# A change to a kernel

A Trainium2 kernel in Tile for eight cores. Each change is traced through the code before it is run; then its result is given, and at the end why.

## The inputs

From the reference program:

~~~python
kernel_name = 'mk_flamingo_gated_d1_seqx_r4_073d47'
~~~

The reference program's inputs, by name, type and shape, before any split over the cores:

~~~text
x: bfloat16 [32, 128, 256]
ctx_1024: bfloat16 [32, 128, 256]
g_xattn: bfloat16 [1]
g_ffn: bfloat16 [1]
L0_xattn_igate_w: bfloat16 [8, 768]
L0_xattn_igate_b: bfloat16 [8]
L0_xattn_fgate_w: bfloat16 [8, 768]
L0_xattn_fgate_b: bfloat16 [8]
L0_xattn_ln_scale: bfloat16 [256]
L0_ffn_wg: bfloat16 [256, 8]
L0_ffn_w1: bfloat16 [8, 256, 1024]
L0_ffn_b1: bfloat16 [8, 1024]
L0_ffn_w2: bfloat16 [8, 1024, 256]
L0_ffn_b2: bfloat16 [8, 256]
~~~

## The kernel

This version passes the check below. Parts that the changes do not touch are left out, as marked.

~~~python
import numpy as np
from concourse import mybir
import concourse.bass as bass
F32 = mybir.dt.float32
BF16 = mybir.dt.bfloat16
U32 = mybir.dt.uint32
I32 = mybir.dt.int32
ALU = mybir.AluOpType
ACT = mybir.ActivationFunctionType
AX = mybir.AxisListType
ET = mybir.EngineType
NB = 4
S = 128
D = 256
NH = 8
DH = 32
E = 8
H = 1024
HC = 8
C = 96
# ... lines 21 to 28 left out
def kernel(tc, ins, outs):
    nc = tc.nc
    x, ctx = ins["x"], ins["ctx_1024"]
    out = outs[0]
    w1, b1, w2, b2 = ins["L0_ffn_w1"], ins["L0_ffn_b1"], ins["L0_ffn_w2"], ins["L0_ffn_b2"]
    wg = ins["L0_ffn_wg"]
    with (
        tc.sbuf_pool(name="const", bufs=1) as cp,
        tc.sbuf_pool(name="work", bufs=2) as wp,
        tc.psum_pool(name="psum", bufs=8) as pp,
        tc.manual_schedule(engines={ET.PE, ET.Activation, ET.DVE, ET.Pool, ET.SP}),
    ):
# ... lines 41 to 67 stand in the diff
            b = cp.tile([128, HC, D], BF16, name=f"w2_{e}")
            nc.sync.dma_start(out=a[:], in_=w1[e].rearrange("(c p) h -> p c h", p=128))
            nc.sync.dma_start(out=b[:], in_=w2[e].rearrange("(c p) d -> p c d", p=128))
            w1_sb.append(a)
            w2_sb.append(b)
        def warm(n, cols=512):
            wt = one([128, 512], F32, "wt")
            for _ in range(n):
                nc.tensor.matmul(wt[:, 0:cols], lhsT=ones_b[:], rhs=ones_w[:, 0:cols], start=True, stop=True)
        ident = cp.tile([128, 128], BF16, name="ident")
        ident_f = cp.tile([128, 128], F32, name="ident_f")
        ones_b = cp.tile([128, 128], BF16, name="ones_b")
# ... lines 80 to 82 left out
        wpad = cp.tile([128, 7, NB, 64], BF16, name="wpad")
        a_st = cp.tile([128, 128], BF16, name="a_st")
        m_st = cp.tile([128, 128], BF16, name="m_st")
        zeros_f = cp.tile([32, 128], F32, name="zeros_f")
        mean_b = cp.tile([128, 128], BF16, name="mean_b")
        eps5 = cp.tile([128, 1], F32, name="eps5")
# ... lines 89 to 96 stand in the diff
        nc.vector.memset(wpad[:], 0.0)
        nc.vector.memset(eps5[:], 1e-5)
        nc.vector.memset(lnq[:], float(-0.5 * np.log(DH)))
        nc.vector.memset(brow[:], 0.0)
        nc.gpsimd.affine_select(out=ident[:], in_=ident[:], compare_op=ALU.not_equal, fill=1.0,
                                base=0, pattern=[[-1, 128]], channel_multiplier=1)
        nc.gpsimd.tensor_copy(ident_f[:], ident[:])
        nc.gpsimd.affine_select(out=maskT[:], in_=maskT[:], compare_op=ALU.is_ge, fill=MASKED,
                                base=0, pattern=[[1, 128]], channel_multiplier=-1)
        nc.gpsimd.memset(a_st[:], 0.0)
        nc.gpsimd.memset(m_st[:], 0.0)
        nc.gpsimd.memset(zeros_f[:], 0.0)
        sel = cp.tile([128, 32], BF16, name="sel")
        nc.gpsimd.tensor_add(sel[:], ident[:, 0:32], ident[:, 32:64])
        nsel = cp.tile([128, 32], BF16, name="nsel")
        nc.gpsimd.tensor_scalar_mul(nsel[:], sel[:], -1.0)
# ... lines 113 to 119 stand in the diff
        kT = [cp.tile([128, 2, 2, S], BF16, name=f"kT{g}") for g in range(2)]
# ... lines 121 to 147 stand in the diff
            brow[0:1, :].rearrange("p (k b h) -> p k b h", k=2, b=NB),
# ... lines 149 to 171 stand in the diff
                for n, c in enumerate((2, 3, 4, 5)):
# ... lines 173 to 178 stand in the diff
                pair = [one([128, 4, S], F32, "qk") for _ in range(2)]
                tiles += pair
                for i in range(2):
                    for c in range(2):
                        for j2 in range(2):
                            r0 = 32 * (2 * jj + j2)
                            o = pair[j2][:, 2 * i + c, :]
                            nc.tensor.matmul(o, lhsT=kT[g][r0:r0 + 32, c, i, :], rhs=xT[g][r0:r0 + 32, c, i, :],
                                             start=True, stop=False)
                            nc.tensor.matmul(o, lhsT=kT[g][r0:r0 + 32, c, i, :], rhs=nmu[g][r0:r0 + 32, i, :],
                                             start=False, stop=True)
                yield tiles
# ... lines 191 to 234 stand in the diff
        lt_tab = cp.tile([128, 8, 8], F32, name="lt_tab")
        nc.gpsimd.affine_select(out=ustrict[:], in_=ones_b[:], compare_op=ALU.is_gt, fill=0.0,
                                base=0, pattern=[[1, 128]], channel_multiplier=-1)
        nc.gpsimd.iota(iota1[:], pattern=[[1, C]], base=1, channel_multiplier=0,
                       allow_small_or_imprecise_dtypes=True)
        nc.gpsimd.iota(iota8[:], pattern=[[1, E]], base=0, channel_multiplier=0,
                       allow_small_or_imprecise_dtypes=True)
        nc.gpsimd.memset(mhalf[:], -0.5)
# ... lines 243 to 269 stand in the diff
            L = one([128, 4, S], F32, "L")
            nc.tensor.matmul(L[:], lhsT=ident[:], rhs=maskT[:].unsqueeze(1).to_broadcast([128, 4, S]),
# ... lines 272 to 287 stand in the diff
        x2 = cp.tile([128, NB, D], F32, name="x2")
        x2n = cp.tile([128, NB, D], BF16, name="x2n")
        m12 = cp.tile([128, NB, 3, E], BF16, name="m12")
        gk = cp.tile([128, NB, 2], F32, name="gk")
        posm = cp.tile([128, NB, E], BF16, name="posm")
        pos = cp.tile([128, NB, 2, E], F32, name="pos")
        P = [cp.tile([128, 2, E, C], BF16, name=f"P{g}") for g in range(2)]
        xg = [cp.tile([128, 2, E, C], BF16, name=f"xg{g}") for g in range(2)]
        def rstd_pool(mv, name):
            ve = wp.tile([128, 2], F32, name=name + "_ve")
            nc.gpsimd.tensor_scalar_add(ve[:], mv[:, :, 1], 1e-5)
            r = wp.tile([128, 2], F32, name=name)
            nc.gpsimd.tensor_tensor(out=r[:], in0=ve[:], in1=mhalf[:], op=ALU.pow)
            return r
        def rstd_act(mv, name):
            ve = wp.tile([128, 2], F32, name=name + "_ve")
            nc.scalar.activation(ve[:], mv[:, :, 1], ACT.Ln, bias=eps5[:])
            r = wp.tile([128, 2], F32, name=name)
            nc.scalar.activation(r[:], ve[:], ACT.Exp, scale=-0.5)
            return r
        def weigh(g, qks, cT):
            for j in range(4):
                nc.vector.tensor_tensor(out=cT[:, :, j].rearrange("p b c s -> p b (c s)"),
                                        in0=qks[j][:].rearrange("p (b c) s -> p b (c s)", b=2),
                                        in1=dT[g][:, :, j].rearrange("p b c s -> p b (c s)"), op=ALU.mult)
        def weigh_batch(g, i, qks, cT):
            for j in range(4):
                nc.vector.tensor_tensor(out=cT[:, i, j], in0=qks[j][:, 2 * i:2 * i + 2, :], in1=dT[g][:, i, j],
                                        op=ALU.mult)
        def value(g, i, cT):
            hv = one([128, NH, DH + 1], F32, "hv")
            for h in range(NH):
                nc.tensor.matmul(hv[:, h, :], lhsT=cT[:, i, h % 4, h // 4, :], rhs=vaug[:, 2 * g + i, h, :],
                                 start=(h == 0), stop=(h == 7))
            return hv
        def values(g, cT):
            hvs = []
            nr = wp.tile([128, 2, NH, 1], F32, name="nr")
            for i in range(2):
                hvs.append(value(g, i, cT))
                nc.vector.tensor_copy(nr[:, i, :, 0], hvs[i][:, :, DH])
            nc.vector.scalar_tensor_tensor(out=nr[:], in0=nr[:], scalar=-1.0, in1=nr[:], op0=ALU.mult, op1=ALU.max)
            return hvs, nr
        def normalize(g, hvs, nr):
            nc.vector.scalar_tensor_tensor(out=nr[:, :, :, 0], in0=nr[:, :, :, 0], scalar=1e-6,
                                           in1=en[:, 2 * g:2 * g + 2, :], op0=ALU.add, op1=ALU.max)
            nc.vector.reciprocal(nr[:], nr[:])
            hn = wp.tile([128, 2, NH, DH], F32, name="hn")
            for i in range(2):
                nc.vector.tensor_tensor(out=hn[:, i], in0=hvs[i][:, :, 0:DH],
                                        in1=nr[:, i].to_broadcast([128, NH, DH]), op=ALU.mult)
            return hn[:].rearrange("p b h d -> p b (h d)")
        def stats(src, name):
            mv = wp.tile([128, 2, 2], F32, name=name)
            sts = []
            for i in range(2):
                st = wp.tile([128, 6], F32, name=name + "_st")
                nc.vector.bn_stats(st[:], src(i))
                sts.append(st)
            for i in range(2):
                nc.vector.bn_aggr(mv[:, i, :], sts[i][:])
            return mv
        def scaled(hnf, mv):
            t = wp.tile([128, 2, D], F32, name="t")
            for i in range(2):
                nc.vector.scalar_tensor_tensor(out=t[:, i, :], in0=hnf[:, i, :], scalar=mv[:, i, 0:1], in1=lnsg[:],
                                               op0=ALU.subtract, op1=ALU.mult)
            return t
        def residual(g, t, r):
            for i in range(2):
                nc.vector.scalar_tensor_tensor(out=x2[:, 2 * g + i, :], in0=t[:, i, :], scalar=r[:, i:i + 1],
# ... lines 359 to 368 stand in the diff
            x2T = wp.tile([128, 2, 2, 2, 128], BF16, name="x2T")
            for n in range(2):
                xT_ps = one([128, 2, 2, 128], BF16, "xT_ps")
# ... lines 372 to 382 stand in the diff
                for n, (a, b) in enumerate(((0, 0), (0, 1), (1, 0))):
                    for c in range(2):
                        nc.tensor.matmul(lg[:, i, :], lhsT=x2T[:, a, i, c, :], rhs=wgh[:, b, c, :],
                                         start=(n == 0 and c == 0), stop=(n == 2 and c == 1))
            return lg
        def choose(g, lg):
            top = wp.tile([128, 2, 8], F32, name="top")
            idx = wp.tile([128, 2, 8], U32, name="idx")
            for i in range(2):
# ... lines 392 to 419 stand in the diff
            nc.tensor.matmul(pr[:], lhsT=ustrict[:], rhs=mg, start=True, stop=False)
            nc.tensor.matmul(pr[:, 1], lhsT=ones_b[:], rhs=mg[:, 0], start=False, stop=(g == 0))
            if g == 1:
                for n in range(2):
                    nc.tensor.matmul(pr[:, :, 0:2, :], lhsT=ones_b[:],
                                     rhs=m12[:, n:n + 1, 0:2, :].to_broadcast([128, 2, 2, E]),
                                     start=False, stop=(n == 1))
            nc.vector.scalar_tensor_tensor(out=posm[:, 2 * g:2 * g + 2, :], in0=pr[:, :, 2, :], scalar=1.0,
                                           in1=mg[:, :, 2, :], op0=ALU.add, op1=ALU.mult)
# ... lines 429 to 441 stand in the diff
            nc.gpsimd.tensor_tensor(out=dl[:], in0=dl[:], in1=r3[:], op=ALU.mult)
            th = wp.tile([128, 2], F32, name="th")
            nc.scalar.activation(th[:], dl[:], ACT.Tanh, scale=0.5)
# ... lines 445 to 526 stand in the diff
        hTs = {}
        def up(g, e):
            hT = wp.tile([128, HC, C], BF16, tag="hT", name="hT")
            hTs[(g, e)] = hT
            for hf in range(2):
                hps = one([128, 4, C], F32, "hps")
                for k in range(4):
                    hc = hf * 4 + k
                    for c in range(2):
                        nc.tensor.matmul(hps[:, k, :], lhsT=w1_sb[e][:, c, hc * 128:(hc + 1) * 128],
                                         rhs=xg[g][:, c, e, :], start=(c == 0), stop=(c == 1))
                if hf == 1 and (g == 1 or e in (0, 6, 7)):
                    hb = wp.tile([128, 4, C], F32, name="hb")
                    nc.vector.tensor_tensor(
                        out=hb[:], in0=hps[:],
                        in1=b1T[:, e * HC + 4:e * HC + 8].unsqueeze(2).to_broadcast([128, 4, C]), op=ALU.add)
                    nc.scalar.activation(hT[:, 4:8, :], hb[:], ACT.Gelu)
                else:
                    for k in range(4):
                        hc = hf * 4 + k
                        nc.scalar.activation(hT[:, hc, :], hps[:, k, :], ACT.Gelu,
                                             bias=b1T[:, e * HC + hc:e * HC + hc + 1])
        def down(g, e, halves=(0, 1)):
            hT = hTs[(g, e)]
            yp = one([128, len(halves), C], F32, "yp")
            for n, f in enumerate(halves):
# ... lines 553 to 556 left out
            nc.vector.tensor_tensor(out=yT[g][:, h0:h0 + n, e * C:(e + 1) * C], in0=yp[:],
                                    in1=b1T[:, 64 + 2 * e + h0:64 + 2 * e + h0 + n].unsqueeze(2).to_broadcast([128, n, C]),
                                    op=ALU.add)
        def back(g, ks):
            yb = one([128, len(ks), 2, 128], BF16, "yb")
            for n, k in enumerate(ks):
                for f in range(2):
                    nc.tensor.transpose(yb[:, n, f, :], yT[g][:, f, k * 128:(k + 1) * 128], ident[:])
# ... lines 565 to 567 left out
        def leftovers():
            flag = nc.values_load(over[0:1, 0:1], engines=[ET.PE, ET.Activation, ET.DVE, ET.SP, ET.Pool],
                                  min_val=0, max_val=1, skip_runtime_bounds_check_because="the flag is the result of a comparison")
            bank = one([128, 512], F32, "acc")
            accs[0] = bank[:].rearrange("p (i d) -> p i d", i=2)
            with tc.If(flag != 0, preferred_fallthrough_block=False):
                go = cp.tile([128, NB, E], F32, name="go")
                for g in range(2):
                    nc.vector.scalar_tensor_tensor(out=go[:, 2 * g:2 * g + 2], in0=posm[:, 2 * g:2 * g + 2, :],
                                                   scalar=float(C), in1=Gs[g][:], op0=ALU.is_gt, op1=ALU.mult)
                xo = cp.tile([128, 2, NB, 128], BF16, tag="big2", name="xo")
                for c in range(2):
                    for b in range(NB):
                        nc.tensor.matmul(bank[:, b * 128:(b + 1) * 128], lhsT=x2n[:, b, c * 128:(c + 1) * 128],
                                         rhs=ident[:], start=True, stop=True)
                    nc.vector.tensor_copy(xo[:, c], bank[:].rearrange("p (b s) -> p b s", b=NB))
                w1o = cp.tile([128, 2, H], BF16, tag="big3", name="w1o")
                w2o = cp.tile([128, HC, D], BF16, tag="big4", name="w2o")
                b1o = cp.tile([128, HC], F32, name="b1o")
                b2o = cp.tile([128, D], BF16, name="b2o")
                g1o = cp.tile([128, NB, 1], F32, name="g1o")
                ho = [cp.tile([128, 4, NB, 128], BF16, tag=f"big{n}", name=f"ho{n}") for n in range(2)]
                with tc.For_i(0, E, 1) as e:
                    nc.sync.dma_start(out=w1o[:], in_=w1[bass.ds(e, 1)].rearrange("o (c p) h -> p (o c) h", p=128))
                    nc.sync.dma_start(out=w2o[:], in_=w2[bass.ds(e, 1)].rearrange("o (c p) d -> p (o c) d", p=128))
                    nc.vector.tensor_copy(b1o[:], b1T[:, bass.ds(e * HC, HC)])
                    nc.sync.dma_start(out=b2o[:], in_=b2[bass.ds(e, 1)].rearrange("o d -> (o d)").partition_broadcast(128))
                    nc.vector.tensor_copy(g1o[:], go[:, :, bass.ds(e, 1)])
                    for hc in range(HC):
                        ho_ps = bank[:].rearrange("p (b s) -> p b s", b=NB)
# ... lines 598 to 610 left out
        def counts():
# ... lines 612 to 626 left out
            with tc.collective(replica_groups=GROUPS, shared_outs=[cnt_all[:]], sems=1) as cc:
                (recv,) = cc.sems
                inc = cc.remote_dma_broadcast_einops(cnt_all[:], cnt[:], remote_sem=recv, repeat="R p f -> S p R f")
# ... lines 630 to 644 left out
        def gates(g, off):
            kp = wp.tile([128, 2, 2, E], F32, name="kp")
            nc.gpsimd.tensor_tensor(out=kp[:], in0=pos[:, 2 * g:2 * g + 2],
                                    in1=off[:, 0:1, :].rearrange("p o (k e) -> p o k e", k=2).to_broadcast([128, 2, 2, E]),
                                    op=ALU.add)
            nc.gpsimd.tensor_scalar(kp[:], kp[:], CAP, None, ALU.is_lt)
            nc.gpsimd.tensor_tensor(out=kp[:], in0=kp[:], in1=m12[:, 2 * g:2 * g + 2, 0:2, :], op=ALU.mult)
            nc.gpsimd.tensor_tensor(out=kp[:], in0=kp[:],
                                    in1=gk[:, 2 * g:2 * g + 2, :].unsqueeze(3).to_broadcast([128, 2, 2, E]),
                                    op=ALU.mult)
            nc.gpsimd.tensor_tensor(out=Gs[g][:], in0=kp[:, :, 0, :], in1=kp[:, :, 1, :], op=ALU.add)
        def gated(g, i):
            if True:
                nc.vector.tensor_tensor(out=Gp[g][:, i], in0=P[g][:, i],
                                        in1=Gs[g][:, i, :].unsqueeze(2).to_broadcast([128, E, C]), op=ALU.mult)
        def turn(g):
            for i in range(2):
                pT_ps = one([128, K6, 128], BF16, "pT_ps")
                for k in range(K6):
                    nc.tensor.transpose(pT_ps[:, k, :],
                                        Gp[g][:, i].rearrange("p e c -> p (e c)")[:, k * 128:(k + 1) * 128], ident[:])
                nc.vector.tensor_copy(pgT[g][:, i], pT_ps[:])
                yield
        fin = [cp.tile([128, 2, D], BF16, name=f"fin{g}") for g in range(2)]
        fin_all = [cp.tile([128, 8, 2, D], BF16, name=f"fin_all{g}") for g in range(2)]
        def combine(g, k):
            if k == 0 and g == 1:
                accs[1] = one([128, 2, D], F32, "acc")[:]
# ... lines 673 to 675 left out
        def finish_group(g, pieces):
            fa_ = fin_all[g]
            w = 2 // pieces
            with tc.collective(replica_groups=GROUPS, shared_outs=[fa_[:]], sems=pieces) as cc:
                incs = []
                for n in range(pieces):
                    sl = slice(n * w, (n + 1) * w)
                    nc.vector.tensor_tensor(out=fin[g][:, sl], in0=accs[g][:, sl], in1=x2[:, 2 * g + n * w:2 * g + (n + 1) * w, :],
                                            op=ALU.add)
                    incs.append(cc.remote_dma_broadcast_einops(
                        fa_[:, :, sl].rearrange("p r i d -> p r (i d)"), fin[g][:, sl].rearrange("p i d -> p (i d)"),
                        remote_sem=cc.sems[n], repeat="R p f -> S p R f"))
                for n in range(pieces):
                    sl = slice(n * w, (n + 1) * w)
                    cc.wait_inc(cc.sems[n], incs[n], acquire=[fa_[:, :, sl]])
                    for i in range(n * w, (n + 1) * w):
                        nc.sync.dma_start(out=out[:, :, :].rearrange("(r b) s d -> b s r d", b=NB)[2 * g + i],
                                          in_=fa_[:, :, i, :])
        offs = []
        def side():
            weigh(1, qks1, cT[1])
            yield
            yield
            yield
            hv1, nr1 = values(1, cT[1])
            hnf = normalize(1, hv1, nr1)
            yield
            mv = stats(lambda i: hnf[:, i, :], "mv2")
            r = rstd_pool(mv, "r2")
            yield
            t = scaled(hnf, mv)
            residual(1, t, r)
            yield
            high(2)
            high(3)
            yield
            low(2)
            low(3)
            yield
            yield
            x2T = x2_turn(1)
            mv3 = stats(lambda i: x2[:, 2 + i, :], "mv3")
            r3 = rstd_pool(mv3, "r3")
            yield
            lg = logits(1, x2T)
            top = choose(1, lg)
# ... lines 722 to 749 stand in the diff
                back(0, (2, 3))
            next(s1, None)
            down(0, e)
            next(s1, None)
        up(1, 0)
# ... lines 755 to 757 left out
        for e in range(E):
# ... lines 759 to 766 left out
            if e == 3:
                next(t0)
                next(t0)
# ... lines 770 to 774 left out
            if e == 5:
                next(t1)
                next(t1)
# ... lines 778 to 793 left out
~~~

## The check

Each version is built for the chip and then run in the instruction-level simulator with its race detector on. The run must end, and the outputs must be finite and agree with the reference within bounds. A version can fail by a data race, a semaphore race, a deadlock, NaN or inf, wrong values, a read of memory that it has not written, or a refusal by the build. The simulator fills memory that was never written with NaN and refuses most reads of bytes that still belong to an earlier tile. Tile gives a tile its slot at its first write; tiles of one tag take their slots in the order in which the code first writes them, while other ready work may be reordered; a deadlock over slots is found when the kernel is built.

## Change 1, to the kernel above

~~~diff
--- before.py
+++ after.py
@@ -41,27 +41,28 @@
         def one(shape, dtype, name):
             return pp.tile(shape, dtype, tag="bank", name=name)
         x_sb = [cp.tile([128, 2, D], BF16, name=f"x_sb{g}") for g in range(2)]
-        c_sb = [cp.tile([128, 2, D], BF16, name=f"c_sb{g}") for g in range(2)]
+        c_all = cp.tile([128, NB, D], BF16, name="c_all")
+        c_sb = [c_all[:, 2 * g:2 * g + 2] for g in range(2)]
         gw_nat = cp.tile([16, 3 * D], BF16, name="gw_nat")
         gb_nat = cp.tile([1, 2, NH], BF16, name="gb_nat")
-        for g in range(2):
-            nc.sync.dma_start(out=x_sb[g][:], in_=x[2 * g:2 * g + 2].rearrange("b s d -> s b d"))
-            nc.scalar.dma_start(out=c_sb[g][:], in_=ctx[2 * g:2 * g + 2].rearrange("b s d -> s b d"))
-        nc.sync.dma_start(out=gw_nat[0:8, :], in_=ins["L0_xattn_igate_w"][:, :])
-        nc.sync.dma_start(out=gw_nat[8:16, :], in_=ins["L0_xattn_fgate_w"][:, :])
-        nc.scalar.preload_act_table_set("natural_log_exp_and_others")
         lns_b = cp.tile([128, D], BF16, name="lns_b")
         g_b = cp.tile([128, 2], BF16, name="g_b")
         wg_sb = cp.tile([128, 2, E], BF16, name="wg_sb")
         b12_nat = cp.tile([80, 128], BF16, name="b12_nat")
+        nc.sync.dma_start(out=x_sb[0][:], in_=x[0:2].rearrange("b s d -> s b d"))
+        nc.scalar.dma_start(out=c_all[:], in_=ctx[:, :, :].rearrange("b s d -> s b d"))
+        nc.sync.dma_start(out=x_sb[1][:], in_=x[2:4].rearrange("b s d -> s b d"))
+        nc.scalar.dma_start(out=gw_nat[0:8, :], in_=ins["L0_xattn_igate_w"][:, :])
+        nc.sync.dma_start(out=gw_nat[8:16, :], in_=ins["L0_xattn_fgate_w"][:, :])
+        nc.scalar.preload_act_table_set("natural_log_exp_and_others")
         nc.sync.dma_start(out=gb_nat[:, 0, :], in_=ins["L0_xattn_igate_b"][:].unsqueeze(0))
         nc.sync.dma_start(out=gb_nat[:, 1, :], in_=ins["L0_xattn_fgate_b"][:].unsqueeze(0))
+        nc.sync.dma_start(out=wg_sb[:], in_=wg.rearrange("(c p) e -> p c e", p=128))
+        nc.sync.dma_start(out=b12_nat[0:64, :], in_=b1.rearrange("e (c p) -> (e c) p", p=128))
+        nc.sync.dma_start(out=b12_nat[64:80, :], in_=b2.rearrange("e (c p) -> (e c) p", p=128))
         nc.sync.dma_start(out=g_b[:, 0:1], in_=ins["g_xattn"][:].partition_broadcast(128))
         nc.sync.dma_start(out=g_b[:, 1:2], in_=ins["g_ffn"][:].partition_broadcast(128))
         nc.sync.dma_start(out=lns_b[:], in_=ins["L0_xattn_ln_scale"][:].partition_broadcast(128))
-        nc.sync.dma_start(out=wg_sb[:], in_=wg.rearrange("(c p) e -> p c e", p=128))
-        nc.sync.dma_start(out=b12_nat[0:64, :], in_=b1.rearrange("e (c p) -> (e c) p", p=128))
-        nc.sync.dma_start(out=b12_nat[64:80, :], in_=b2.rearrange("e (c p) -> (e c) p", p=128))
         w1_sb, w2_sb = [], []
         for e in range(E):
             a = cp.tile([128, 2, H], BF16, name=f"w1_{e}")
@@ -89,8 +90,8 @@
         lnq = cp.tile([128, 1], F32, name="lnq")
         brow = cp.tile([128, 64], BF16, name="brow")
         vaug = cp.tile([128, NB, NH, DH + 1], BF16, name="vaug")
+        nc.vector.memset(ones_b[:], 1.0)
         nc.vector.memset(ident[:], 0.0)
-        nc.vector.memset(ones_b[:], 1.0)
         nc.vector.memset(ones_w[:], 0.0)
         nc.vector.memset(maskT[:], 0.0)
         nc.vector.memset(mean_b[:], -1.0 / D)
@@ -113,7 +114,7 @@
         nc.gpsimd.memset(vaug[:, :, :, DH:DH + 1], 1.0)
         for g in range(2):
             nc.gpsimd.tensor_copy(vaug[:, 2 * g:2 * g + 2, :, 0:DH],
-                                  c_sb[g][:].rearrange("p b (h d) -> p b h d", h=NH))
+                                  c_sb[g].rearrange("p b (h d) -> p b h d", h=NH))
         warm(4)
         mv1 = cp.tile([128, NB, 2], F32, name="mv1")
         xT = [cp.tile([128, 2, 2, S], BF16, name=f"xT{g}") for g in range(2)]
@@ -121,27 +122,33 @@
         nmu = [cp.tile([128, 2, S], BF16, name=f"nmu{g}") for g in range(2)]
         tps = [[one([128, 2, 2, S], BF16, f"tp{g}{n}") for n in range(2)] for g in range(2)]
         gwT_ps = one([128, 6, 16], BF16, "gwT_ps")
-        for g in range(2):
-            for n, src in enumerate((x_sb[g], c_sb[g])):
-                for i in range(2):
-                    for c in range(2):
-                        nc.tensor.transpose(tps[g][n][:, c, i, :], src[:, i, c * 128:(c + 1) * 128], ident[:])
+        for g, n in ((0, 0), (0, 1), (1, 1), (1, 0)):
+            src = (x_sb[g], c_sb[g])[n]
+            for i in range(2):
+                for c in range(2):
+                    nc.tensor.transpose(tps[g][n][:, c, i, :], src[:, i, c * 128:(c + 1) * 128], ident[:])
         for c in range(6):
             nc.tensor.transpose(gwT_ps[:, c, :], gw_nat[:, c * 128:(c + 1) * 128], ident[0:16, 0:16])
         sts = [cp.tile([128, 6], F32, name=f"st1_{b}") for b in range(NB)]
-        for b in range(NB):
+        for b in range(3):
             nc.vector.bn_stats(sts[b][:], x_sb[b // 2][:, b % 2, :])
-        for b in range(NB):
-            nc.vector.bn_aggr(mv1[:, b, :], sts[b][:])
         nc.scalar.copy(xT[0][:], tps[0][0][:])
         nc.vector.tensor_copy(kT[0][:], tps[0][1][:])
+        nc.vector.tensor_copy(kT[1][:], tps[1][1][:])
         nc.scalar.copy(xT[1][:], tps[1][0][:])
-        nc.scalar.copy(kT[1][:], tps[1][1][:])
+        nc.vector.bn_stats(sts[3][:], x_sb[1][:, 1, :])
         for b in range(NB):
             nc.vector.tensor_copy(
                 wpad[:, 0:6, b, :].rearrange("p c (k j) -> p c k j", k=2)[:, :, :, b * 8:b * 8 + 8],
                 gwT_ps[:].rearrange("p c (k j) -> p c k j", k=2))
+        for b in range(NB):
+            nc.vector.bn_aggr(mv1[:, b, :], sts[b][:])
         nc.vector.tensor_tensor(out=wpad[:, 6], in0=wpad[:, 0], in1=wpad[:, 1], op=ALU.add)
+        mu_ps = [one([128, 2, S], F32, f"mu_ps{g}") for g in range(2)]
+        for g in range(2):
+            for c in range(2):
+                nc.tensor.matmul(mu_ps[g][:], lhsT=mean_b[:], rhs=xT[g][:, c], start=(c == 0), stop=(c == 1))
+            nc.scalar.copy(nmu[g][:], mu_ps[g][:])
         lnve = cp.tile([128, NB], F32, name="lnve")
         nc.scalar.activation(lnve[:], mv1[:, :, 1], ACT.Ln, bias=eps5[:])
         nc.gpsimd.tensor_copy(
@@ -149,23 +156,9 @@
             gb_nat[:].unsqueeze(2).to_broadcast([1, 2, NB, NH]))
         lnve_b = cp.tile([128, 2, NB, NH], F32, name="lnve_b")
         nc.gpsimd.tensor_copy(lnve_b[:], lnve[:].unsqueeze(1).unsqueeze(3).to_broadcast([128, 2, NB, NH]))
-        mu_ps = [one([128, 2, S], F32, f"mu_ps{g}") for g in range(2)]
-        for g in range(2):
-            for c in range(2):
-                nc.tensor.matmul(mu_ps[g][:], lhsT=mean_b[:], rhs=xT[g][:, c], start=(c == 0), stop=(c == 1))
-            nc.scalar.copy(nmu[g][:], mu_ps[g][:])
         lr_ps = one([64, S], F32, "lr_ps")
         gkv_ps = one([64, S], F32, "gkv_ps")
         gq_ps = one([64, S], F32, "gq_ps")
-        nc.tensor.matmul(lr_ps[:], lhsT=lnve_b[:].rearrange("p k b h -> p (k b h)"), rhs=ident_f[:],
-                         start=True, stop=True)
-        rrow = wp.tile([64, S], F32, name="rrow")
-        nc.scalar.activation(rrow[:], lr_ps[:], ACT.Exp, scale=-0.5)
-        for c in (0, 1, 6):
-            for b in range(NB):
-                src = xT[b // 2][:, c, b % 2, :] if c < 2 else nmu[b // 2][:, b % 2, :]
-                nc.tensor.matmul(gq_ps[:], lhsT=wpad[:, c, b, :], rhs=src,
-                                 start=(b == 0 and c == 0), stop=(b == 3 and c == 6))
         for g in range(2):
             for i in range(2):
                 b = 2 * g + i
@@ -173,6 +166,19 @@
                     nc.tensor.matmul(gkv_ps[:], lhsT=wpad[:, c, b, :], rhs=kT[g][:, c % 2, i, :],
                                      start=(b == 0 and n == 0), stop=False)
         nc.tensor.matmul(gkv_ps[:], lhsT=brow[:], rhs=ones_b[:], start=False, stop=True)
+        for c in (0, 1):
+            for b in range(NB):
+                nc.tensor.matmul(gq_ps[:], lhsT=wpad[:, c, b, :], rhs=xT[b // 2][:, c, b % 2, :],
+                                 start=(b == 0 and c == 0), stop=False)
+        nc.tensor.matmul(lr_ps[:], lhsT=lnve_b[:].rearrange("p k b h -> p (k b h)"), rhs=ident_f[:],
+                         start=True, stop=True)
+        for b in range(NB):
+            nc.tensor.matmul(gq_ps[:], lhsT=wpad[:, 6, b, :], rhs=nmu[b // 2][:, b % 2, :],
+                             start=False, stop=(b == 3))
+        rrow = wp.tile([64, S], F32, name="rrow")
+        nc.scalar.activation(rrow[:], lr_ps[:], ACT.Exp, scale=-0.5)
+        lrh = wp.tile([32, S], F32, name="lrh")
+        nc.scalar.copy(lrh[:], lr_ps[0:32, :])
         def scores(g):
             tiles = []
             for jj in range(2):
@@ -191,44 +197,60 @@
         sc0 = scores(0)
         next(sc0)
         qks0 = next(sc0)
-        warm(10)
+        wgf = cp.tile([128, 2, E], F32, name="wgf")
+        ones_f = cp.tile([128, 128], F32, name="ones_f")
+        nc.gpsimd.memset(ones_f[:], 1.0 / D)
+        nc.gpsimd.tensor_copy(wgf[:], wg_sb[:])
+        wgc = cp.tile([128, 2, E], F32, name="wgc")
+        wgh = cp.tile([128, 2, 2, E], BF16, name="wgh")
+        b1T = cp.tile([128, 80], F32, name="b1T")
+        wgm = one([128, E], F32, "wgm")
+        for c in range(2):
+            nc.tensor.matmul(wgm[:], lhsT=ones_f[:], rhs=wgf[:, c, :], start=(c == 0), stop=(c == 1))
+        b1T_ps = one([128, 80], BF16, "b1T_ps")
+        nc.tensor.transpose(b1T_ps[:], b12_nat[:], ident[0:80, 0:80])
         tg = cp.tile([128, 2], F32, name="tg")
         tgh = cp.tile([128, 2], F32, name="tgh")
         lnsg = cp.tile([128, D], F32, name="lnsg")
+        gt = wp.tile([64, S], F32, name="gt")
+        nc.vector.tensor_tensor(out=gt[:], in0=gq_ps[:], in1=rrow[:], op=ALU.mult)
+        nc.vector.tensor_tensor(out=gt[:], in0=gkv_ps[:], in1=gt[:], op=ALU.add)
+        fa = wp.tile([32, S], F32, name="fa")
+        fm = wp.tile([32, S], F32, name="fm")
+        nc.scalar.activation(fa[:], gt[32:64, :], ACT.Abs)
+        nc.scalar.activation(fa[:], fa[:], ACT.Exp, scale=-1.0)
+        nc.scalar.activation(fa[:], fa[:], ACT.Ln, bias=1.0)
         nc.scalar.activation(tg[:], g_b[:], ACT.Exp, scale=2.0)
+        nc.vector.tensor_scalar(fm[:], gt[32:64, :], 0.0, None, ALU.min)
+        nc.vector.tensor_tensor(out=wgc[:], in0=wgf[:], in1=wgm[:].unsqueeze(1).to_broadcast([128, 2, E]),
+                                op=ALU.subtract)
+        nc.vector.tensor_copy(b1T[:], b1T_ps[:])
+        ncs = wp.tile([32, S], F32, name="ncs")
+        nc.vector.tensor_tensor_scan(out=ncs[:], data0=fa[:], data1=fm[:], initial=0.0,
+                                     op0=ALU.add, op1=ALU.subtract)
+        na = wp.tile([32, S], F32, name="na")
+        nc.vector.scalar_tensor_tensor(out=na[:], in0=ncs[:], scalar=-1.0, in1=gt[0:32, :],
+                                       op0=ALU.mult, op1=ALU.subtract)
+        nc.scalar.copy(a_st[0:32, :], na[:])
+        nc.gpsimd.tensor_tensor(out=a_st[32:64, :], in0=na[:], in1=a_st[0:32, :], op=ALU.subtract)
+        nm = wp.tile([32, S], F32, name="nm")
+        nc.vector.tensor_tensor_scan(out=nm[:], data0=na[:], data1=zeros_f[:], initial=3.0e38,
+                                     op0=ALU.min, op1=ALU.add)
+        mr = wp.tile([32, S], F32, name="mr")
+        nc.vector.scalar_tensor_tensor(out=mr[:], in0=lrh[:], scalar=-0.5, in1=nm[:],
+                                       op0=ALU.mult, op1=ALU.add)
+        nc.vector.tensor_copy(m_st[0:32, :], mr[:])
+        nd = wp.tile([32, S], F32, name="nd")
+        nc.vector.tensor_tensor(out=m_st[32:64, :], in0=mr[:], in1=m_st[0:32, :], op=ALU.subtract)
+        nc.vector.tensor_tensor(out=nd[:], in0=nm[:], in1=ncs[:], op=ALU.add)
         nc.gpsimd.tensor_scalar_add(tg[:], tg[:], 1.0)
         nc.vector.reciprocal(tg[:], tg[:])
         nc.gpsimd.tensor_scalar(tg[:], tg[:], -2.0, 1.0, ALU.mult, ALU.add)
         nc.gpsimd.tensor_scalar_mul(lnsg[:], lns_b[:], tg[:, 0:1])
         nc.gpsimd.tensor_scalar_mul(tgh[:, 0:1], tg[:, 1:2], 0.5)
         nc.gpsimd.tensor_scalar_mul(tgh[:, 1:2], tg[:, 1:2], -0.5)
-        gt = wp.tile([64, S], F32, name="gt")
-        nc.vector.tensor_tensor(out=gt[:], in0=gq_ps[:], in1=rrow[:], op=ALU.mult)
-        nc.vector.tensor_tensor(out=gt[:], in0=gkv_ps[:], in1=gt[:], op=ALU.add)
-        fa = wp.tile([32, S], F32, name="fa")
-        nc.scalar.activation(fa[:], gt[32:64, :], ACT.Abs)
-        nc.scalar.activation(fa[:], fa[:], ACT.Exp, scale=-1.0)
-        nc.scalar.activation(fa[:], fa[:], ACT.Ln, bias=1.0)
-        lf = wp.tile([32, S], F32, name="lf")
-        nc.vector.scalar_tensor_tensor(out=lf[:], in0=gt[32:64, :], scalar=0.0, in1=fa[:],
-                                       op0=ALU.min, op1=ALU.subtract)
-        cs = wp.tile([32, S], F32, name="cs")
-        nc.vector.tensor_tensor_scan(out=cs[:], data0=lf[:], data1=zeros_f[:], initial=0.0,
-                                     op0=ALU.add, op1=ALU.add)
-        na = wp.tile([32, S], F32, name="na")
-        nc.vector.tensor_tensor(out=na[:], in0=cs[:], in1=gt[0:32, :], op=ALU.subtract)
-        nm = wp.tile([32, S], F32, name="nm")
-        nc.vector.tensor_tensor_scan(out=nm[:], data0=na[:], data1=zeros_f[:], initial=3.0e38,
-                                     op0=ALU.min, op1=ALU.add)
-        nc.vector.tensor_copy(a_st[0:32, :], na[:])
-        mr = wp.tile([32, S], F32, name="mr")
-        nc.vector.scalar_tensor_tensor(out=mr[:], in0=lr_ps[0:32, :], scalar=-0.5, in1=nm[:],
-                                       op0=ALU.mult, op1=ALU.add)
-        nc.vector.tensor_tensor(out=a_st[32:64, :], in0=na[:], in1=a_st[0:32, :], op=ALU.subtract)
-        nc.vector.tensor_copy(m_st[0:32, :], mr[:])
-        nd = wp.tile([32, S], F32, name="nd")
-        nc.vector.tensor_tensor(out=m_st[32:64, :], in0=mr[:], in1=m_st[0:32, :], op=ALU.subtract)
-        nc.vector.tensor_tensor(out=nd[:], in0=nm[:], in1=cs[:], op=ALU.subtract)
+        nc.gpsimd.tensor_copy(wgh[:, 0], wgc[:])
+        nc.gpsimd.tensor_tensor(out=wgh[:, 1], in0=wgc[:], in1=wgh[:, 0], op=ALU.subtract)
         iota1 = cp.tile([128, C], BF16, name="iota1")
         iota8 = cp.tile([128, E], F32, name="iota8")
         mhalf = cp.tile([128, 2], F32, name="mhalf")
@@ -243,27 +265,6 @@
         nc.gpsimd.memset(lt_tab[:], 1.0)
         nc.gpsimd.affine_select(out=lt_tab[:], in_=lt_tab[:], compare_op=ALU.is_gt, fill=0.0,
                                 base=0, pattern=[[1, 8], [-1, 8]], channel_multiplier=0)
-        wgf = cp.tile([128, 2, E], F32, name="wgf")
-        ones_f = cp.tile([128, 128], F32, name="ones_f")
-        nc.gpsimd.memset(ones_f[:], 1.0 / D)
-        nc.gpsimd.tensor_copy(wgf[:], wg_sb[:])
-        wgc = cp.tile([128, 2, E], F32, name="wgc")
-        wgh = cp.tile([128, 2, 2, E], BF16, name="wgh")
-        b1T = cp.tile([128, 80], F32, name="b1T")
-        def router_weights_mm():
-            wgm = one([128, E], F32, "wgm")
-            for c in range(2):
-                nc.tensor.matmul(wgm[:], lhsT=ones_f[:], rhs=wgf[:, c, :], start=(c == 0), stop=(c == 1))
-            b1T_ps = one([128, 80], BF16, "b1T_ps")
-            nc.tensor.transpose(b1T_ps[:], b12_nat[:], ident[0:80, 0:80])
-            return wgm, b1T_ps
-        def router_weights(tiles):
-            wgm, b1T_ps = tiles
-            nc.vector.tensor_tensor(out=wgc[:], in0=wgf[:], in1=wgm[:].unsqueeze(1).to_broadcast([128, 2, E]),
-                                    op=ALU.subtract)
-            nc.gpsimd.tensor_copy(wgh[:, 0], wgc[:])
-            nc.gpsimd.tensor_tensor(out=wgh[:, 1], in0=wgc[:], in1=wgh[:, 0], op=ALU.subtract)
-            nc.vector.tensor_copy(b1T[:], b1T_ps[:])
         dT = [cp.tile([128, 2, 4, 2, S], BF16, tag=f"big{g}", name=f"dT{g}") for g in range(2)]
         en = cp.tile([128, NB, NH], F32, name="en")
         def mask():
@@ -272,16 +273,20 @@
                              start=True, stop=False)
             return L
         def decay(g, i, jj, L, act=True):
+            decay_a(g, i, jj, L)
+            decay_m(g, i, jj, L)
+            if act:
+                decay_exp(g, i, jj, L)
+        def decay_a(g, i, jj, L):
             k0 = 16 * g + 8 * i
             cols = nsel[:, k0:k0 + 8].rearrange("p (c j) -> p j c", c=2)[:, 2 * jj:2 * jj + 2, :]
             nc.tensor.matmul(L[:].rearrange("p (j c) s -> p j c s", j=2), lhsT=a_st[:],
                              rhs=cols.unsqueeze(3).to_broadcast([128, 2, 2, S]), start=False, stop=False)
+        def decay_m(g, i, jj, L):
             for n in range(4):
-                k = k0 + 4 * (n % 2) + 2 * jj + n // 2
+                k = 16 * g + 8 * i + 4 * (n % 2) + 2 * jj + n // 2
                 nc.tensor.matmul(L[:, n, :], lhsT=sel[:, k:k + 1].to_broadcast([128, 128]), rhs=m_st[:],
                                  start=False, stop=(n == 3))
-            if act:
-                decay_exp(g, i, jj, L)
         def decay_exp(g, i, jj, L):
             nc.scalar.activation(dT[g][:, i, 2 * jj:2 * jj + 2].rearrange("p j c s -> p (j c s)"),
                                  L[:].rearrange("p n s -> p (n s)"), ACT.Exp, bias=lnq[:])
@@ -359,10 +364,7 @@
                                                in1=x_sb[g][:, i, :], op0=ALU.mult, op1=ALU.add)
         x2h = cp.tile([128, 2, NB, D], BF16, tag="big4", name="x2h")
         def high(b):
-            if b < 2:
-                nc.scalar.copy(x2h[:, 0, b, :], x2[:, b, :])
-            else:
-                nc.gpsimd.tensor_copy(x2h[:, 0, b, :], x2[:, b, :])
+            nc.gpsimd.tensor_copy(x2h[:, 0, b, :], x2[:, b, :])
         def low(b):
             nc.vector.tensor_tensor(out=x2h[:, 1, b, :], in0=x2[:, b, :], in1=x2h[:, 0, b, :], op=ALU.subtract)
         def x2_turn(g):
@@ -372,11 +374,17 @@
                 for i in range(2):
                     for c in range(2):
                         nc.tensor.transpose(xT_ps[:, i, c, :], x2h[:, n, 2 * g + i, c * 128:(c + 1) * 128], ident[:])
-                if n == 0 and g == 0:
-                    nc.scalar.copy(x2T[:, n], xT_ps[:])
-                else:
-                    nc.vector.tensor_copy(x2T[:, n], xT_ps[:])
+                nc.vector.tensor_copy(x2T[:, n], xT_ps[:])
             return x2T
+        x2T0 = cp.tile([128, 2, 2, 2, 128], BF16, name="x2T0")
+        def x2_turn_f(i):
+            ps = one([128, 2, 128], F32, "x2f")
+            for c in range(2):
+                nc.tensor.transpose(ps[:, c, :], x2[:, i, c * 128:(c + 1) * 128], ident_f[:])
+            nc.scalar.copy(x2T0[:, 0, i], ps[:])
+            return ps
+        def low_f(i, ps):
+            nc.vector.tensor_tensor(out=x2T0[:, 1, i], in0=ps[:], in1=x2T0[:, 0, i], op=ALU.subtract)
         def logits(g, x2T):
             lg = one([128, 2, E], F32, "lg")
             for i in range(2):
@@ -392,28 +400,15 @@
                 nc.vector.max(top[:, i, :], lg[:, i, :])
             for i in range(2):
                 nc.vector.max_index(idx[:, i, :], top[:, i, :], lg[:, i, :])
-            idf = wp.tile([128, 2, 2], F32, name="idf")
-            nc.vector.tensor_copy(idf[:], idx[:, :, 0:2])
             mg = m12[:, 2 * g:2 * g + 2]
             nc.vector.tensor_tensor(out=mg[:, :, 0:2, :], in0=iota8[:].unsqueeze(1).unsqueeze(1).to_broadcast([128, 2, 2, E]),
-                                    in1=idf[:].unsqueeze(3).to_broadcast([128, 2, 2, E]), op=ALU.is_equal)
+                                    in1=idx[:, :, 0:2].unsqueeze(3).to_broadcast([128, 2, 2, E]), op=ALU.is_equal)
             nc.vector.tensor_tensor(out=mg[:, :, 2, :], in0=mg[:, :, 0, :], in1=mg[:, :, 1, :], op=ALU.add)
             return top
         def normed(g, mv3, r3):
-            nmr = wp.tile([128, 2], F32, name="nmr")
-            if g == 0:
-                nc.vector.scalar_tensor_tensor(out=nmr[:], in0=mv3[:, :, 0], scalar=-1.0, in1=r3[:],
-                                               op0=ALU.mult, op1=ALU.mult)
-            else:
-                nc.gpsimd.tensor_tensor(out=nmr[:], in0=mv3[:, :, 0], in1=r3[:], op=ALU.mult)
-                nc.gpsimd.tensor_scalar_mul(nmr[:], nmr[:], -1.0)
-            for i in range(2):
-                if g == 0:
-                    nc.scalar.activation(x2n[:, 2 * g + i, :], x2[:, 2 * g + i, :], ACT.Identity,
-                                         scale=r3[:, i:i + 1], bias=nmr[:, i:i + 1])
-                else:
-                    nc.gpsimd.tensor_scalar(x2n[:, 2 * g + i, :], x2[:, 2 * g + i, :], r3[:, i:i + 1],
-                                            nmr[:, i:i + 1], ALU.mult, ALU.add)
+            for i in range(2):
+                nc.gpsimd.tensor_scalar(x2n[:, 2 * g + i, :], x2[:, 2 * g + i, :], mv3[:, i, 0:1], r3[:, i:i + 1],
+                                        ALU.subtract, ALU.mult)
         def places(g):
             pr = one([128, 2, 3, E], F32, "pr")
             mg = m12[:, 2 * g:2 * g + 2]
@@ -429,13 +424,11 @@
             return pr
         def keep_pos(g, pr):
             nc.vector.tensor_copy(pos[:, 2 * g:2 * g + 2], pr[:, :, 0:2, :])
-        def onehot(g, hf):
-            if True:
-                for i in range(2):
-                    nc.vector.tensor_tensor(
-                        out=P[g][:, i, hf * 4:hf * 4 + 4, :], in0=iota1[:].unsqueeze(1).to_broadcast([128, 4, C]),
-                        in1=posm[:, 2 * g + i, hf * 4:hf * 4 + 4].unsqueeze(2).to_broadcast([128, 4, C]),
-                        op=ALU.is_equal)
+        def onehot(g, e0, n):
+            for i in range(2):
+                nc.vector.tensor_tensor(
+                    out=P[g][:, i, e0:e0 + n, :], in0=iota1[:].unsqueeze(1).to_broadcast([128, n, C]),
+                    in1=posm[:, 2 * g + i, e0:e0 + n].unsqueeze(2).to_broadcast([128, n, C]), op=ALU.is_equal)
         def split(g, top, r3):
             dl = wp.tile([128, 2], F32, name="dl")
             nc.gpsimd.tensor_tensor(out=dl[:], in0=top[:, :, 0], in1=top[:, :, 1], op=ALU.subtract)
@@ -445,82 +438,82 @@
             for k in range(2):
                 nc.gpsimd.tensor_scalar(gk[:, 2 * g:2 * g + 2, k], th[:], tgh[:, k:k + 1], tgh[:, 0:1],
                                         ALU.mult, ALU.add)
-        def dispatch(g, hf, c):
-            xp = one([128, 4, C], F32, "xp")
+        def dispatch(g, e0, n, c):
+            xp = one([128, n, C], F32, "xp")
             for i in range(2):
                 nc.tensor.matmul(xp[:], lhsT=x2n[:, 2 * g + i, c * 128:(c + 1) * 128],
-                                 rhs=P[g][:, i, hf * 4:hf * 4 + 4, :], start=(i == 0), stop=(i == 1))
+                                 rhs=P[g][:, i, e0:e0 + n, :], start=(i == 0), stop=(i == 1))
             if c == 0:
-                nc.vector.tensor_copy(xg[g][:, c, hf * 4:hf * 4 + 4, :], xp[:])
+                nc.vector.tensor_copy(xg[g][:, c, e0:e0 + n, :], xp[:])
             else:
-                nc.scalar.copy(xg[g][:, c, hf * 4:hf * 4 + 4, :], xp[:])
+                nc.scalar.copy(xg[g][:, c, e0:e0 + n, :], xp[:])
         cT = [cp.tile([128, 2, 4, 2, S], BF16, tag=f"big{2 + g}", name=f"cT{g}") for g in range(2)]
         Ls = [mask() for _ in range(4)]
+        warm(4)
         hv0, nr0 = [], [wp.tile([128, NH, 1], F32, name=f"nr0_{i}") for i in range(2)]
         hn0 = wp.tile([128, 2, NH, DH], F32, name="hn")
         hnf0 = hn0[:].rearrange("p b h d -> p b (h d)")
         mv0 = wp.tile([128, 2, 2], F32, name="mv2")
-        for i in range(2):
-            for jj in range(2):
-                decay(0, i, jj, Ls[2 * i + jj])
+        t0_ = wp.tile([128, 2, D], F32, name="t")
+        st20 = [wp.tile([128, 6], F32, name=f"st20_{i}") for i in range(2)]
+        todo = [(0, 0), (0, 1), (1, 0), (1, 1)]
+        decay_a(0, 0, 0, Ls[0])
+        decay_a(0, 0, 1, Ls[1])
+        for n, (i, jj) in enumerate(todo):
+            if n >= 2:
+                decay_a(0, i, jj, Ls[n])
+            decay_m(0, i, jj, Ls[n])
+            decay_exp(0, i, jj, Ls[n])
         nd_ps = one([128, 32], F32, "nd_ps")
         nc.tensor.transpose(nd_ps[:], nd[:], ident_f[0:32, 0:32])
         nc.scalar.activation(en[:].rearrange("p b h -> p (b h)"), nd_ps[:], ACT.Exp)
-        for i in range(2):
-            weigh_batch(0, i, qks0, cT[0])
-            decay(1, 0, i, mask())
-            hv0.append(value(0, i, cT[0]))
-            nc.scalar.activation(nr0[i][:, :, 0], hv0[i][:, :, DH], ACT.Abs)
+        late = [mask()]
+        decay(1, 0, 0, late[0], act=False)
+        weigh_batch(0, 0, qks0, cT[0])
+        hv0.append(value(0, 0, cT[0]))
+        nc.scalar.activation(nr0[0][:, :, 0], hv0[0][:, :, DH], ACT.Abs)
+        decay_exp(1, 0, 0, late[0])
+        decay(1, 0, 1, mask())
+        weigh_batch(0, 1, qks0, cT[0])
+        hv0.append(value(0, 1, cT[0]))
+        nc.scalar.activation(nr0[1][:, :, 0], hv0[1][:, :, DH], ACT.Abs)
+        decay(1, 1, 0, mask())
+        decay(1, 1, 1, mask())
         sc1 = scores(1)
-        late = [mask(), mask()]
         next(sc1)
+        qks1 = next(sc1)
         for i in range(2):
             nc.vector.scalar_tensor_tensor(out=nr0[i][:, :, 0], in0=nr0[i][:, :, 0], scalar=1e-6,
                                            in1=en[:, i, :], op0=ALU.add, op1=ALU.max)
             nc.vector.reciprocal(nr0[i][:], nr0[i][:])
             nc.vector.tensor_tensor(out=hn0[:, i], in0=hv0[i][:, :, 0:DH],
                                     in1=nr0[i][:].to_broadcast([128, NH, DH]), op=ALU.mult)
-        st20 = [wp.tile([128, 6], F32, name=f"st20_{i}") for i in range(2)]
-        for i in range(2):
             nc.vector.bn_stats(st20[i][:], hnf0[:, i, :])
-        for i in range(2):
             nc.vector.bn_aggr(mv0[:, i, :], st20[i][:])
+            nc.vector.scalar_tensor_tensor(out=t0_[:, i, :], in0=hnf0[:, i, :], scalar=mv0[:, i, 0:1], in1=lnsg[:],
+                                     op0=ALU.subtract, op1=ALU.mult)
         r0 = rstd_act(mv0, "r2")
-        decay(1, 1, 0, late[0])
-        decay(1, 1, 1, late[1], act=False)
-        qks1 = next(sc1)
-        wgm_ = router_weights_mm()
-        t0_ = scaled(hnf0, mv0)
         residual(0, t0_, r0)
-        high(0)
-        high(1)
-        router_weights(wgm_)
-        low(0)
-        low(1)
-        warm(4)
         mv30 = wp.tile([128, 2, 2], F32, name="mv3")
         st30 = [wp.tile([128, 6], F32, name=f"st30_{i}") for i in range(2)]
-        nc.vector.bn_stats(st30[0][:], x2[:, 0, :])
-        x2T0 = x2_turn(0)
-        decay_exp(1, 1, 1, late[1])
-        nc.scalar.preload_act_table_set("gelu_and_others")
-        nc.vector.bn_stats(st30[1][:], x2[:, 1, :])
+        xf = [x2_turn_f(i) for i in range(2)]
+        for i in range(2):
+            nc.vector.bn_stats(st30[i][:], x2[:, i, :])
+            low_f(i, xf[i])
         for i in range(2):
             nc.vector.bn_aggr(mv30[:, i, :], st30[i][:])
-        r30 = rstd_pool(mv30, "r3")
-        warm(2)
+        r30 = rstd_act(mv30, "r3")
+        nc.scalar.preload_act_table_set("gelu_and_others")
         lg0 = logits(0, x2T0)
         warm(5)
         top0 = choose(0, lg0)
         normed(0, mv30, r30)
         pr0 = places(0)
-        onehot(0, 0)
-        warm(5)
-        dispatch(0, 0, 0)
-        dispatch(0, 0, 1)
-        onehot(0, 1)
-        keep_pos(0, pr0)
-        split(0, top0, r30)
+        onehot(0, 0, 2)
+        warm(3)
+        dispatch(0, 0, 2, 0)
+        dispatch(0, 0, 2, 1)
+        onehot(0, 2, 2)
         K6 = E * C // 128
         yT = [cp.tile([128, 2, E * C], BF16, name=f"yT{g}") for g in range(2)]
         y = [cp.tile([128, K6, D], BF16, name=f"y{g}") for g in range(2)]
@@ -722,28 +715,33 @@
             normed(1, mv3, r3)
             yield
             pr = places(1)
-            onehot(1, 0)
+            onehot(1, 0, 4)
             split(1, top, r3)
             yield
-            onehot(1, 1)
+            onehot(1, 4, 4)
             yield
             offs.append(counts())
-            dispatch(1, 0, 0)
-            dispatch(1, 0, 1)
-            yield
-            dispatch(1, 1, 0)
-            dispatch(1, 1, 1)
+            dispatch(1, 0, 4, 0)
+            dispatch(1, 0, 4, 1)
+            yield
+            dispatch(1, 4, 4, 0)
+            dispatch(1, 4, 4, 1)
             yield
             keep_pos(1, pr)
             yield
         s1 = side()
         up(0, 0)
-        for hf in (1,):
-            dispatch(0, hf, 0)
-            dispatch(0, hf, 1)
+        dispatch(0, 2, 2, 0)
+        dispatch(0, 2, 2, 1)
+        onehot(0, 4, 4)
+        keep_pos(0, pr0)
+        split(0, top0, r30)
         for e in range(E):
             if e + 1 < E:
                 up(0, e + 1)
+            if e == 1:
+                dispatch(0, 4, 4, 0)
+                dispatch(0, 4, 4, 1)
             if e == 4:
                 back(0, (0, 1))
             if e == 7:
~~~

### Trace

**Step 1. Hunks in order.**
- Loads: `c_sb` becomes two views of one tile `c_all`, and the DMA order and queues change.
- Memsets: `ones_b` moves ahead of `ident`.
- `vaug`: `c_sb[g]` is now a view.
- Transposes run (0,0),(0,1),(1,1),(1,0). `kT[1]` is evacuated by DVE, `bn_stats` is split 3+1, and the `mu_ps` banks move earlier.
- `gkv`, `gq` and `lr` matmuls are reordered, with a new tile `lrh`.
- Router banks `wgm` and `b1T_ps` move up, `warm(10)` goes, and the gate chain uses `ncs`.
- The matmuls of `decay` are split into `decay_a` and `decay_m`.
- `high` and `x2_turn` lose their g=0 branches; `x2_turn_f`, `low_f` and `x2T0` are new.
- `choose` compares against U32 `idx`; `normed` uses Pool.
- `onehot` and `dispatch` take `(e0, n)`.
- Main sequence: `warm(4)` after `Ls`, and a new order of decay, value and scores.
- Tail: dispatches of group 0 are spread over the e loop.

**Step 2. Loads.** `c_sb = [c_all[:, 2 * g:2 * g + 2] ...]` covers batches 0-1 and 2-3. One DMA writes all of it, `src[:, i, ...]` indexes the view, and `c_sb[g].rearrange` needs no `[:]`. All four batches arrive. The weight loads are only reordered, and each tile is declared before its DMA.

**Step 3. Front banks.** The pool is `pp`, `bufs=8`, tag "bank". First writes: wt, tp00, tp01, tp11, tp10, gwT, mu0, mu1 make eight. Then gkv takes wt's slot, since wt has no reader. gq and lr take slots of transposed tiles, which are freed by `nc.scalar.copy(xT[0]...)` and the `kT` copies. None of those copies waits on a later PE instruction. `wpad` is filled from `gwT_ps` before `gkv` reads it; `brow` is written by Pool before its matmul. This closes.

**Step 4. gq group.** `start` is true only at c=0, b=0, and `stop` at b=3 of the c=6 loop. The `lr` matmul stands in the middle but in another bank, so its bit clearing cannot touch gq. The Trainium skill's PSUM page limits the clear to the output's own bank.

**Step 5. Scores and the router.** `scores(0)` takes two tiles per jj, and `tiles += pair` gives `qks0` four tiles of 4·128·4 = 2048 bytes, one bank each. Live: gkv, gq, lr, four qk = 7. `wgm` is the eighth, `b1T_ps` the ninth. Does PE stall for ever? `lr_ps` is read only by `rrow` and `lrh`, both on ACT ahead of anything that needs `b1T_ps`. Its slot therefore comes free: live is gkv, gq, qk×4, wgm, b1T = 8. `lrh` replaces the later read of `lr_ps`, so the release is early. Closed.

**Step 6. Gate arithmetic.** The scan computes state + fa − fm, with fm = min(f,0) and fa = log(1+exp(−|f|)), so `ncs` is the old −cs. `na` = −ncs − i = cs − i, as before. `nd` = nm + ncs = nm − cs, as before. `a_st[32:64]` is now written by Pool from inputs at partitions 0-31. The Trainium skill says each Pool core serves its own 16 partitions and does not settle this shifted form for `tensor_tensor`; a small doubt stays.

**Step 7. The four masks.** `Ls = [mask() for _ in range(4)]` writes four L tiles of one bank each. Slots needed: four. gkv and gq are freed by the two `gt` operations, wgm by `wgc`, b1T_ps by `tensor_copy(b1T...)`. None of these needs a mask. After the masks the live banks are qk0 to qk3 and L0 to L3, exactly 8 of 8.

**Step 8. The new `warm(4)`.** It stands on the next line after `Ls`. Its body is `wt = one([128, 512], F32, "wt")`, a fresh tile of tag "bank", first written by a PE matmul. It is the ninth live bank. What could free one of the eight?
- L0 is freed after `decay_exp(0, 0, 0, Ls[0])`, on ACT. That reads L0 after `decay_a` and `decay_m`, both PE matmuls written after `warm(4)`.
- L1, L2 and L3 are the same.
- qk0 to qk3 are freed after both calls `weigh_batch(0, 0, qks0, ...)` and `weigh_batch(0, 1, qks0, ...)`. These read `dT[0]`, which `decay_exp` writes, so they too stand behind the decay matmuls.

The wait is: warm's first matmul needs a slot; every slot needs a PE matmul behind it.

**Step 9. Can the decays run ahead of the warm matmuls?** The context holds `tc.manual_schedule(engines={ET.PE, ET.Activation, ET.DVE, ET.Pool, ET.SP})`, with PE listed. On its face that keeps PE in written order. Only a builder that moved `decay_a` in front of the blocked matmul would escape. The earlier text agrees with written order: its `warm(10)` stood where seven banks were live and made the eighth, and no warm stood between the masks and the decays. The removed `warm(10)` does not help here, and its tile would have been gone by then.

**Step 10. Remaining places, briefly.** After the decays, `nd_ps`, `late[0]`, the `hv0` tiles and the later masks find slots as the exponentials drain. `scores(1)` adds four beside two `hv0`, which fits. `x2_turn_f` transposes F32 with `ident_f` into F32, legal on output dtype. `low_f` reads `ps` after the ACT copy. `idx` as U32 holds values 0 to 7, exact when converted. `normed` gives (x−mean)·r, equal to the old form.

**Step 11. Tail indices.** `up(0,1)` at e=0 uses the slice dispatched by `(0,0,2)`. `up(0,2)` at e=1 follows `dispatch(0,2,2,·)`. `dispatch(0,4,4,·)` at e=1 precedes `up(0,4)` at e=3, and `onehot(0,4,4)` stands before the loop. `pr0` is freed by `keep_pos(0, pr0)`, which waits on no new PE work. These close.

**Step 12. Weighing.** The fault met first is the ninth bank at `warm(4)`: eight banks held, each released only by PE work behind the warm matmul. It holds on every timing as long as PE keeps written order, and it would be found as a slot deadlock at build. The Pool write across partitions ranks below. The forecast is a deadlock.

Verdict before the run: it deadlocks (chance of passing: 9 in 100).

### Result

The version deadlocked.

~~~text
concourse.bass_interp.DeadlockException: Deadlock detected!
Tile wt_431 (needed by I-432, InstMatmult from kernel.py::77) is waiting for a slot of tag 'bank' of pool 'psum' (bufs=8); all of that tag's slots are held by L_423, L_425, L_427, L_429, qk_311, qk_312, qk_329, qk_330.
If the tiles on a line above must be live at the same time, raise bufs= for their tag or give some of them another tag.
Core 0, ins I-433, InstMatmult from kernel.py::77 deadlocked waiting for instruction I-432, InstMatmult from kernel.py::77 to start in instruction I-433
Core 0, ins I-434, InstMatmult from kernel.py::77 deadlocked waiting for instruction I-433, InstMatmult from kernel.py::77 to start in instruction I-434
Core 0, ins I-443, InstMatmult from kernel.py::283 deadlocked waiting for instruction I-435, InstMatmult from kernel.py::77 to start in instruction I-443
Core 0, ins I-444, InstMatmult from kernel.py::283 deadlocked waiting for instruction I-443, InstMatmult from kernel.py::283 to start in instruction I-444
Core 0, ins I-445, InstMatmult from kernel.py::288 deadlocked waiting for instruction I-444, InstMatmult from kernel.py::283 to start in instruction I-445
Core 0, ins I-445, InstMatmult from kernel.py::288 deadlocked waiting for instruction I-443, InstMatmult from kernel.py::283 to start in instruction I-445
Core 0, ins I-446, InstMatmult from kernel.py::288 deadlocked waiting for instruction I-445, InstMatmult from kernel.py::288 to start in instruction I-446
Core 0, ins I-447, InstMatmult from kernel.py::288 deadlocked waiting for instruction I-446, InstMatmult from kernels/tile_own_ae249690
~~~

## Trying a fix

Step 8 found it: wt_431 is the ninth bank of bufs=8, beside L_423, L_425, L_427, L_429, qk_311, qk_312, qk_329 and qk_330. The added `warm(4)` must take its slot before the masks hold theirs; putting it ahead of `Ls` keeps the warming.

~~~diff
--- before.py
+++ after.py
@@ -449,6 +449,6 @@
                 nc.scalar.copy(xg[g][:, c, e0:e0 + n, :], xp[:])
         cT = [cp.tile([128, 2, 4, 2, S], BF16, tag=f"big{2 + g}", name=f"cT{g}") for g in range(2)]
+        warm(4)
         Ls = [mask() for _ in range(4)]
-        warm(4)
         hv0, nr0 = [], [wp.tile([128, NH, 1], F32, name=f"nr0_{i}") for i in range(2)]
         hn0 = wp.tile([128, 2, NH, DH], F32, name="hn")
~~~

Before the masks, the gkv, gq, wgm and b1T_ps banks are freed by DVE operations that need no later PE work, so wt gets a slot. It has no reader and frees that slot after its fourth matmul. The masks then reach eight banks, and the exponentials drain them. Later, two hv, four qk and two x2f make eight at most. The main risk is a hidden fault in the U32 comparison or the reordered tail. Chance of passing: 82 in 100.

The patched version passed the check.

The run confirms that the swapped lines build and pass; the patched version was not run on a chip. The patch cures the fault and keeps all four warm matmuls. It gives up only their place between masks and decays. The try's "must take its slot before the masks hold theirs" is false: after the loop that calls `decay_exp`, `wt` could take a drained mask's bank. No run tested that place or the other hunks alone.

## Why change 1 failed

The deciding rule comes from the code and the message: a new tile needs a slot whose release does not stand behind its own first write on an engine whose written order is kept. Before the change these lines were protected because no warm stood between the masks and the decays, so the decay matmuls could run on the full pool and the exponentials behind them could free its mask banks.

On a chip. The build stops while the instructions are being ordered, so no program exists and nothing reaches a chip.

The trace in hindsight. The forecast was right, by the true cause. Steps 7 and 8 decided it.

Step 9's open point, whether PE could run the decays first, is settled: I-443 waits for I-435.

Step 2 is false in "The weight loads are only reordered": the input-gate weights, `gw_nat[0:8, :]`, also move from `nc.sync` to `nc.scalar`. Nothing in the outcome turns on it. Step 1 is loose in "spread over the e loop": only the two `dispatch(0, 4, 4, ...)` calls stand inside that loop, as step 11 has it. Step 11 is false in saying that `keep_pos(0, pr0)` waits on no new PE work: DVE is also in `tc.manual_schedule`, and in written order that copy stands behind the bias add of `up(0, 0)` and the copy in `dispatch(0, 2, 2, 0)`, which both read new PE results. This closes no cycle, since the patched version keeps those lines and passes.

Step 6's doubt about the Pool write to `a_st[32:64, :]` concerns a line that the patched version keeps. Pool cores are counted from the operand's start partition, so the shift alone is no fault; the simulator pass proves nothing further about it.

To carry over. When a filler matmul or any new tile is added to a full PSUM tag, list the live tiles at its first write and check that at least one is released by work that neither comes after that write in the same engine's kept order nor waits, through any other engine, on something that does.
